# Earlier projection of the next super-block, query tiles gathered two blocks ahead, and the max-row DMAs issued from the ScalarE queue

A Trainium2 kernel in raw Bass, reviewed for correctness before it was run.

## The reference

~~~python
import numpy as np
import jax
import jax.numpy as jnp
def _softmax(x, axis=-1):
    return jax.nn.softmax(x, axis=axis)
def _gelu(x):
    return jax.nn.gelu(x, approximate=True)
def _silu(x):
    return jax.nn.silu(x)
def _sigmoid(x):
    return jax.nn.sigmoid(x)
def _layernorm(x, axis=-1, eps=1e-05):
    m = jnp.mean(x, axis=axis, keepdims=True)
    v = jnp.var(x, axis=axis, keepdims=True)
    return (x - m) / jnp.sqrt(v + eps)
def _scatter_add(tgt, idx, src, axis=0):
    return tgt.at[idx].add(src)
def _segment_sum(src, seg, n):
    return jax.ops.segment_sum(src, seg, n)
kernel_name = 'mk_seq_postln_d1_jaxref_r4_6c9aba'
def setup_inputs(seed: int=0):
    np.random.seed(seed)
    _w = jnp.asarray
    def _L0_attn_setup():
        import jax, jax.numpy as jnp
        import numpy as np
        D_MODEL = 256
        N_HEADS = 16
        N_GROUPS = 4
        CONTEXT_LEN = 128
        D_H = D_MODEL // N_HEADS
        GROUP_SIZE = N_HEADS // N_GROUPS
        B, S = (4, 512)
        key = jax.random.key(seed)
        ks = jax.random.split(key, 9)
        s = 0.02
        return {'x': jax.random.normal(ks[0], (B, S, D_MODEL), dtype=jnp.float32), 'Wq': jax.random.normal(ks[1], (D_MODEL, D_MODEL), dtype=jnp.float32) * s, 'bq': jax.random.normal(ks[2], (D_MODEL,), dtype=jnp.float32) * s, 'Wk': jax.random.normal(ks[3], (D_MODEL, N_GROUPS * D_H), dtype=jnp.float32) * s, 'bk': jax.random.normal(ks[4], (N_GROUPS * D_H,), dtype=jnp.float32) * s, 'Wv': jax.random.normal(ks[5], (D_MODEL, N_GROUPS * D_H), dtype=jnp.float32) * s, 'bv': jax.random.normal(ks[6], (N_GROUPS * D_H,), dtype=jnp.float32) * s, 'Wo': jax.random.normal(ks[7], (D_MODEL, D_MODEL), dtype=jnp.float32) * s, 'bo': jax.random.normal(ks[8], (D_MODEL,), dtype=jnp.float32) * s}
    _L0_attn_in = _L0_attn_setup()
    def _L0_ffn_setup():
        import jax, jax.numpy as jnp
        import numpy as np
        DIM = 256
        def _reference_tuple_inner(x, W_r, W_k, W_v, mu_r, mu_k):
            B, T, C = x.shape
            x_prev = jnp.concatenate([jnp.zeros((B, 1, C), x.dtype), x[:, :-1, :]], axis=1)
            xr = mu_r * x + (1.0 - mu_r) * x_prev
            xk = mu_k * x + (1.0 - mu_k) * x_prev
            r = jax.nn.sigmoid(jnp.einsum('btc,dc->btd', xr, W_r))
            k = jnp.einsum('btc,dc->btd', xk, W_k)
            k_act = jnp.square(jax.nn.relu(k))
            out = r * jnp.einsum('btc,dc->btd', k_act, W_v)
            new_state = x[:, -1, :]
            return (out, new_state)
        key = jax.random.key(seed)
        ks = jax.random.split(key, 6)
        B, T, C = (8, 512, DIM)
        x = jax.random.normal(ks[0], (B, T, C), dtype=jnp.float32)
        s = 1.0 / np.sqrt(C)
        W_r = jax.random.uniform(ks[1], (C, C), jnp.float32, -s, s)
        W_k = jax.random.uniform(ks[2], (C, C), jnp.float32, -s, s)
        W_v = jax.random.uniform(ks[3], (C, C), jnp.float32, -s, s)
        mu_r = jax.random.uniform(ks[4], (C,), jnp.float32)
        mu_k = jax.random.uniform(ks[5], (C,), jnp.float32)
        return {'x': x, 'W_r': W_r, 'W_k': W_k, 'W_v': W_v, 'mu_r': mu_r, 'mu_k': mu_k}
    _L0_ffn_in = _L0_ffn_setup()
    _d = {'L0_attn_x': _L0_attn_in['x'], 'L0_attn_Wq': _L0_attn_in['Wq'], 'L0_attn_bq': _L0_attn_in['bq'], 'L0_attn_Wk': _L0_attn_in['Wk'], 'L0_attn_bk': _L0_attn_in['bk'], 'L0_attn_Wv': _L0_attn_in['Wv'], 'L0_attn_bv': _L0_attn_in['bv'], 'L0_attn_Wo': _L0_attn_in['Wo'], 'L0_attn_bo': _L0_attn_in['bo'], 'L0_ffn_W_r': _L0_ffn_in['W_r'], 'L0_ffn_W_k': _L0_ffn_in['W_k'], 'L0_ffn_W_v': _L0_ffn_in['W_v'], 'L0_ffn_mu_r': _L0_ffn_in['mu_r'], 'L0_ffn_mu_k': _L0_ffn_in['mu_k']}
    _x0 = _d['L0_attn_x']
    _d['L0_attn_x'] = jax.random.normal(jax.random.fold_in(jax.random.key(seed), 1), (1, 4096, 256), dtype=_x0.dtype)
    del _x0
    return _d
def reference(L0_attn_x, L0_attn_Wq, L0_attn_bq, L0_attn_Wk, L0_attn_bk, L0_attn_Wv, L0_attn_bv, L0_attn_Wo, L0_attn_bo, L0_ffn_W_r, L0_ffn_W_k, L0_ffn_W_v, L0_ffn_mu_r, L0_ffn_mu_k):
    def _L0_attn_ref(x, Wq, bq, Wk, bk, Wv, bv, Wo, bo):
        import jax, jax.numpy as jnp
        import numpy as np
        D_MODEL = 256
        N_HEADS = 16
        N_GROUPS = 4
        CONTEXT_LEN = 128
        D_H = D_MODEL // N_HEADS
        GROUP_SIZE = N_HEADS // N_GROUPS
        B, S = (4, 512)
        b, s = (x.shape[0], x.shape[1])
        q = (x @ Wq + bq).reshape(b, s, N_GROUPS, GROUP_SIZE, D_H)
        q = jnp.transpose(q, (0, 2, 3, 1, 4))
        k = jnp.transpose((x @ Wk + bk).reshape(b, s, N_GROUPS, D_H), (0, 2, 1, 3))
        v = jnp.transpose((x @ Wv + bv).reshape(b, s, N_GROUPS, D_H), (0, 2, 1, 3))
        scores = jnp.einsum('bghqd,bgkd->bghqk', q, k) / jnp.sqrt(jnp.float32(D_H))
        i = jnp.arange(s)
        j = jnp.arange(s)
        upper = (i - CONTEXT_LEN)[:, None] >= j[None, :]
        lower = i[:, None] < j[None, :]
        mask = upper | lower
        scores = jnp.where(mask, jnp.float32(-1000000000.0), scores)
        att = jax.nn.softmax(scores, axis=-1)
        out = jnp.einsum('bghqk,bgkd->bghqd', att, v)
        out = jnp.transpose(out, (0, 3, 1, 2, 4)).reshape(b, s, D_MODEL)
        return out @ Wo + bo
    def _L0_ffn_ref(x, W_r, W_k, W_v, mu_r, mu_k):
        import jax, jax.numpy as jnp
        import numpy as np
        DIM = 256
        def _reference_tuple_inner(x, W_r, W_k, W_v, mu_r, mu_k):
            B, T, C = x.shape
            x_prev = jnp.concatenate([jnp.zeros((B, 1, C), x.dtype), x[:, :-1, :]], axis=1)
            xr = mu_r * x + (1.0 - mu_r) * x_prev
            xk = mu_k * x + (1.0 - mu_k) * x_prev
            r = jax.nn.sigmoid(jnp.einsum('btc,dc->btd', xr, W_r))
            k = jnp.einsum('btc,dc->btd', xk, W_k)
            k_act = jnp.square(jax.nn.relu(k))
            out = r * jnp.einsum('btc,dc->btd', k_act, W_v)
            new_state = x[:, -1, :]
            return (out, new_state)
        return _reference_tuple_inner(x, W_r, W_k, W_v, mu_r, mu_k)[0]
    x = L0_attn_x
    x = _layernorm(x + _L0_attn_ref(x, L0_attn_Wq, L0_attn_bq, L0_attn_Wk, L0_attn_bk, L0_attn_Wv, L0_attn_bv, L0_attn_Wo, L0_attn_bo), axis=-1)
    x = _layernorm(x + _L0_ffn_ref(x, L0_ffn_W_r, L0_ffn_W_k, L0_ffn_W_v, L0_ffn_mu_r, L0_ffn_mu_k), axis=-1)
    return x
_drawn_inputs = setup_inputs
def setup_inputs(seed=0):
    import zlib
    import numpy as np
    out = dict(_drawn_inputs(seed))
    spreads = {}
    factors = {'L0_attn_Wq': 8.0,
     'L0_attn_bq': 8.0,
     'L0_attn_Wk': 8.0,
     'L0_attn_bk': 8.0,
     'L0_attn_Wv': 5.693,
     'L0_attn_bv': 8.0,
     'L0_attn_Wo': 4.586,
     'L0_attn_bo': 2.925,
     'L0_ffn_W_r': 3.18,
     'L0_ffn_mu_r': 6.398}
    for name, (base, spread) in spreads.items():
        noise = np.random.default_rng([zlib.crc32(name.encode()), seed]).standard_normal(out[name].shape)
        drawn = base * np.exp(spread * noise) if base else spread * noise
        out[name] = jnp.asarray(drawn.astype(out[name].dtype))
    for name, factor in factors.items():
        out[name] = (out[name] * factor).astype(out[name].dtype)
    return out
~~~

## The kernel before

This version passed the check below.

Parts that the change does not touch are left out, as marked.

~~~python
from contextlib import ExitStack
import concourse.bass as bass
from concourse import mybir
F32 = mybir.dt.float32
BF16 = mybir.dt.bfloat16
ALU = mybir.AluOpType
ACT = mybir.ActivationFunctionType
AX_X = mybir.AxisListType.X
P = 128
HEADS = 16
GROUPS = 4
HPG = HEADS // GROUPS
WINDOW = 128
BLK = 128
SUB = 32
NSUB = BLK // SUB
TILE_KEYS = WINDOW + SUB
SB_BLKS = 4
SB = SB_BLKS * BLK
NTILE = GROUPS * NSUB
TPB = 3
NMAXB = -(-NTILE // TPB)
NSCORE = 2 * GROUPS
PARTS = 3
Q_PART = (0, 0, 0, 1, 1, 2)
K_PART = (0, 1, 2, 0, 1, 0)
NREP = len(Q_PART)
VCOL = 32
MASKED = -1e30
EPS = 1e-5
def attention_channel_mix(nc, x, Wq, bq, Wk, bk, Wv, bv, Wo, bo, W_r, W_k, W_v, mu_r, mu_k, out):
    S, D = x.shape[1], x.shape[2]
    DH = D // HEADS
    DKV = GROUPS * DH
    DC = D // P
    NBLK = S // BLK
    NSB = S // SB
    QCH = D // P
    NCH = QCH + 1
    ROWS = NREP * DH
    SCALE = float(DH) ** -0.5
# ... lines 42 to 45 left out
    q_dram = nc.dram_tensor("q_parts", [2, PARTS, SB_BLKS, QCH, P, BLK], BF16, kind="Internal").ap()
    k_dram = nc.dram_tensor("k_parts", [PARTS, DKV, S], BF16, kind="Internal").ap()
    SPILLS = 16 * (PARTS * QCH + 1)
    STACKS = 16 * 2 * NREP
    MAX_IN = 16 * HPG
    N_CONST = 8
    N_SMALL = 16 * (QCH * P // DH + 7)
    with ExitStack() as ctx:
        def sb(name, shape, dt=F32):
            return ctx.enter_context(nc.sbuf_tensor(name, shape, dt))
        def bank(name, dt=F32):
            return ctx.enter_context(nc.psum_tensor(name, [P, 512], dt))
        def sem(name):
            return ctx.enter_context(nc.semaphore(name))
# ... lines 60 to 183 left out
        def later(t, n):
            return not isinstance(t, int) or t >= n
        def at(j, par, d):
            return (j + d) % SB_BLKS, par ^ ((j + d) // SB_BLKS & 1)
        def stored(s, j):
# ... lines 189 to 194 left out
        def run(eng, start, step, tail=None):
# ... lines 196 to 204 left out
            for j in range(SB_BLKS, SB_BLKS + 3):
                step(NSB - 1, j, 1, project=False, maxima=False, scores=False)
            if tail:
                tail()
        def behind(t, j, scores, n):
            return later(t, n) and (scores or j - n < SB_BLKS)
        @block.sync
        def _(sp):
            def load_x(s):
                sp.dma_start(x_in[:, :, :], x_sb[s]).then_inc(s_x, 16)
            def spill_q(s, par, m):
                sp.wait_ge(s_lo, s * NCH + m + 1)
                sp.nop(nofuse=True)
                for a in range(PARTS):
                    sp.dma_start(q_dram[par, a, :, m].rearrange("j p t -> p j t"),
                                 parts[:, m, a, :].rearrange("p (j t) -> p j t", t=BLK)).then_inc(s_spill, 16)
            def spill_k(s):
                sp.wait_ge(s_lo, s * NCH + NCH)
                sp.nop(nofuse=True)
                sp.dma_start(k_dram[:, :, bass.ds(s * SB, SB)].rearrange("a p t -> p a t"),
                             parts[0:DKV, QCH]).then_inc(s_spill, 16)
            def stack_q(s, par, rep):
                if rep == 0:
                    sp.wait_ge(s_spill, s * SPILLS + 16 * PARTS * QCH)
                    sp.nop(nofuse=True)
                    if later(s, 2):
                        sp.wait_ge(s_score, scored(s * SB_BLKS - SB_BLKS - 1, NSCORE - 1))
                        sp.nop(nofuse=True)
                sp.dma_start(qs[rep * DH:(rep + 1) * DH, par].rearrange("d j (m x) g t -> d (j m) (x g t)", m=QCH),
                             q_dram[par, Q_PART[rep]].rearrange("j m (d y) t -> d (j m) (y t)", d=DH)
                             ).then_inc(s_stack, 16)
            def stack_k(s, par, rep):
                if rep == 0:
                    sp.wait_ge(s_spill, s * SPILLS + SPILLS)
                    sp.nop(nofuse=True)
                src = k_dram[K_PART[rep]].rearrange("(g d) t -> d g t", d=DH)
                if not later(s, 1):
                    sp.dma_start(ks[rep * DH:(rep + 1) * DH, par, :, WINDOW:], src[:, :, 0:SB]).then_inc(s_stack, 16)
                else:
                    sp.dma_start(ks[rep * DH:(rep + 1) * DH, par],
                                 src[:, :, bass.ds(s * SB - WINDOW, WINDOW + SB)]).then_inc(s_stack, 16)
            def max_in(t, j, par):
                sp.wait_ge(s_maxrow, t + 1)
                sp.nop(nofuse=True)
                for h in range(HPG):
                    sp.dma_start(qs[ROWS:ROWS + PARTS, par, j, h].rearrange("a g t -> a (g t)"),
                                 max_rows[0:PARTS * NTILE, j % 2, h * SUB:(h + 1) * SUB]).then_inc(s_maxin, 16)
            def store(t, buf):
                sp.wait_ge(s_out, t + 1)
                sp.nop(nofuse=True)
                sp.dma_start(out_blk[t], out_t[:, buf]).then_inc(s_store[buf], 16)
            def start():
                load_x(0)
                sp.dma_start(wq_raw[:, :, :], Wq.rearrange("(c p) n -> p c n", p=P)).then_inc(s_wqkv, 16)
                sp.dma_start(wqkv[:, :, D:D + DKV], Wk.rearrange("(c p) n -> p c n", p=P)).then_inc(s_wqkv, 16)
                sp.dma_start(wqkv[:, :, D + DKV:], Wv.rearrange("(c p) n -> p c n", p=P)).then_inc(s_wqkv, 16)
                sp.dma_start(wo[:, :, :], Wo.rearrange("(c p) n -> p c n", p=P)).then_inc(s_wo, 16)
                for n, w in enumerate((W_r, W_k, W_v)):
                    sp.dma_start(w_raw[:, n], w.rearrange("(c p) n -> p c n", p=P)).then_inc(s_wffn, 16)
                sp.wait_ge(s_const, N_CONST)
                sp.nop(nofuse=True)
                for h in range(1, HPG):
                    sp.dma_start(edge_f[h * SUB:(h + 1) * SUB], edge_f[0:SUB]).then_inc(s_edge, 16)
                    sp.dma_start(first_f[h * SUB:(h + 1) * SUB], first_f[0:SUB]).then_inc(s_edge, 16)
                for m in range(QCH):
                    spill_q(0, 0, m)
                for rep in range(NREP):
                    stack_q(0, 0, rep)
                spill_k(0)
                for rep in range(NREP):
                    stack_k(0, 0, rep)
                max_in(0, 0, 0)
            def step(s, j, par, project, maxima, scores):
                t = s * SB_BLKS + j
                if project and j == 0:
                    sp.wait_ge(s_xtr, s * DC + DC)
                    sp.nop(nofuse=True)
                    sp.wait_ge(s_xbo, s + 1)
                    sp.nop(nofuse=True)
                    load_x(s + 1)
                if project and j == 1:
                    for m in range(QCH):
                        spill_q(s + 1, 1 - par, m)
                    for rep in range(NREP // 2):
                        stack_q(s + 1, 1 - par, rep)
                if project and j == 2:
                    for rep in range(NREP // 2, NREP):
                        stack_q(s + 1, 1 - par, rep)
                    spill_k(s + 1)
                    for rep in range(NREP):
                        stack_k(s + 1, 1 - par, rep)
                if behind(t, j, scores, 3):
                    store(t - 3, (j - 3) % 2)
                if maxima:
                    jn, pn = at(j, par, 1)
                    max_in(t + 1, jn, pn)
            def tail():
                for buf in range(2):
                    sp.wait_ge(s_store[buf], 16 * (NBLK // 2) + 1)
                    sp.nop(nofuse=True)
            run(sp, start, step, tail)
        @block.gpsimd
        def _(pool):
            def x_plus_bo(s, par):
                pool.wait_ge(s_x, s * 16 + 16)
                nc.gpsimd.tensor_tensor(x_bo[:, par], x_in[:, :, :],
                                        bo_b[:, :].unsqueeze(1).to_broadcast([P, SB_BLKS, D]), ALU.add).then_inc(s_xbo, 1)
            def rest_of(s, m):
                pool.wait_ge(s_hi, s * NCH + m + 1)
                nc.gpsimd.tensor_tensor(rest[:, m], proj[:, m], parts[:, m, 0], ALU.subtract).then_inc(s_rest, 1)
            def mask(t, i, buf):
                pool.wait_ge(s_exp, scored(t, i))
                pool.nop(nofuse=True)
                v = probs[:, buf, i].rearrange("p (h q) -> p h q", q=BLK)
                sign = 1 if i % 2 else -1
                nc.gpsimd.affine_select(out=v, in_=v, compare_op=ALU.is_ge if i % 2 else ALU.is_gt, fill=0.0,
                                        base=0, pattern=[[0, HPG], [sign, BLK]],
                                        channel_multiplier=-sign).then_inc(s_prob, 1)
            def rstd(u, var, out_, ready, steps, done):
                pool.wait_ge(ready, u * steps + steps)
                nc.gpsimd.tensor_tensor(out_[:, :], var[:, :], minus_half[:, :], ALU.pow).then_inc(done, 1)
            def start():
                nc.gpsimd.memset(ident[:, :], 0.0).then_inc(s_const, 1)
                nc.gpsimd.memset(edge_f[0:SUB], 0.0).then_inc(s_const, 1)
                nc.gpsimd.memset(first_f[0:SUB], 0.0).then_inc(s_const, 1)
                nc.gpsimd.memset(minus_half[:, :], -0.5).then_inc(s_const, 1)
                pool.wait_ge(s_const, 4)
                nc.gpsimd.affine_select(out=ident[:, :], in_=ident[:, :], compare_op=ALU.not_equal, fill=1.0, base=0,
                                        pattern=[[-1, P]], channel_multiplier=1).then_inc(s_ident, 1)
                nc.gpsimd.affine_select(out=edge_f[0:SUB, 0], in_=edge_f[0:SUB, 0], compare_op=ALU.is_gt, fill=MASKED,
                                        base=0, pattern=[[1, SUB]], channel_multiplier=-1).then_inc(s_const, 1)
                nc.gpsimd.affine_select(out=edge_f[0:SUB, 1], in_=edge_f[0:SUB, 1], compare_op=ALU.is_ge, fill=MASKED,
                                        base=0, pattern=[[-1, SUB]], channel_multiplier=1).then_inc(s_const, 1)
                nc.gpsimd.affine_select(out=first_f[0:SUB], in_=first_f[0:SUB], compare_op=ALU.is_ge, fill=MASKED,
                                        base=-WINDOW, pattern=[[SUB, NSUB], [1, TILE_KEYS]],
                                        channel_multiplier=0).then_inc(s_const, 1)
                pool.wait_ge(s_const, 7)
                nc.gpsimd.affine_select(out=first_f[0:SUB, :, WINDOW:], in_=first_f[0:SUB, :, WINDOW:],
                                        compare_op=ALU.is_ge, fill=MASKED, base=0, pattern=[[0, NSUB], [-1, SUB]],
                                        channel_multiplier=1).then_inc(s_const, 1)
                pool.wait_ge(s_small, N_SMALL)
                x_plus_bo(0, 0)
                for m in range(NCH):
                    rest_of(0, m)
            def step(s, j, par, project, maxima, scores):
                t = s * SB_BLKS + j
                if behind(t, j, scores, 3):
                    rstd(t - 3, var2, rstd2, s_ln2, 3, s_rstd2)
                for i in range(NSCORE):
                    if scores and (i % 2 or later(t, 1)):
                        mask(t, i, j % 2)
                    if i == 2 and behind(t, j, scores, 2):
                        u, un = (j - 2) % 2, t - 2
                        pool.wait_ge(s_x2t, un + 1)
                        if later(un, 1):
                            pool.wait_ge(s_x2p, un)
                        nc.gpsimd.tensor_tensor(diff[:, :, :], x2_t[:, u, :, 1:], x2_t[:, u, :, 0:BLK],
                                                ALU.subtract).then_inc(s_diff, 1)
                    if i == 5 and behind(t, j, scores, 2):
                        pool.wait_ge(s_relu, t - 1)
                        nc.gpsimd.tensor_tensor(act_k[:, :, :], relu_k[:, :, :], relu_k[:, :, :],
                                                ALU.mult).then_inc(s_act_k, 1)
                    if project and j == 1 and i in (2, 4, 6):
                        rest_of(s + 1, i // 2 - 1)
                    if project and j == 2 and i == 0:
                        if later(s, 1):
                            pool.wait_ge(s_y1, s * SB_BLKS)
                        x_plus_bo(s + 1, 1 - par)
                if behind(t, j, scores, 1):
                    rstd(t - 1, var1, rstd1, s_ln1, 3, s_rstd1)
            run(pool, start, step)
        @block.scalar
        def _(act):
            def x_t_copy(s, c):
                act.wait_ge(s_xtr, s * DC + c + 1)
                if later(s, 1):
                    act.wait_ge(s_proj, s * NCH)
                nc.scalar.copy(x_t[:, c], proj_ps[:, 0:SB]).then_inc(s_xt, 1)
            def proj_copy(s, m):
                act.wait_ge(s_proj, s * NCH + m + 1)
                if later(s, 1):
                    act.wait_ge(s_lo, s * NCH - NCH + m + 1)
                    if m == QCH:
                        act.wait_ge(s_vtr, s)
                nc.scalar.activation(proj[:, m], proj_ps[:, 0:SB], ACT.Identity,
                                     bias=bias_qkv[:, m:m + 1]).then_inc(s_pcp, 1)
            def max_row_copy(t, j):
                act.wait_ge(s_maxtr, t + 1)
                if later(t, 2):
                    act.wait_ge(s_maxin, t * MAX_IN - MAX_IN)
                nc.scalar.copy(max_rows[0:PARTS * NTILE, j % 2],
                               max_ps[0][0:PARTS * NTILE, 0:P // 2].bitcast(BF16)).then_inc(s_maxrow, 1)
            def exps(t, i, buf):
                act.wait_ge(s_score, scored(t, i))
                if i <= 1 and later(t, 2):
                    act.wait_ge(s_av, t - 1)
                nc.scalar.activation(probs[:, buf, i], score_ps[i % 2][:, :], ACT.Exp, scale=SCALE).then_inc(s_exp, 1)
            def start():
                bq_v = bq.rearrange("(g m h d o) -> m h g d o", g=GROUPS, m=QCH, d=DH, o=1)
                step_d = P // DH
                for m in range(QCH):
                    for hg in range(step_d):
                        act.dma_start(bias_qkv[hg:hg + step_d * (DH - 1) + 1:step_d, m:m + 1],
                                      bq_v[m, hg // GROUPS, hg % GROUPS]).then_inc(s_small, 16)
                act.dma_start(bias_qkv[0:DKV, QCH:], bk.rearrange("(p c) -> p c", c=1)).then_inc(s_small, 16)
                act.dma_start(bias_qkv[DKV:P, QCH:], bv.rearrange("(p c) -> p c", c=1)).then_inc(s_small, 16)
                for w, vec in enumerate((mu_r, mu_k)):
                    for c in range(DC):
                        act.dma_start(mu[:, w, c:c + 1], vec[c * P:(c + 1) * P].rearrange("(p o) -> p o", o=1)).then_inc(s_small, 16)
                act.dma_start(bo_b[:, :], bo.rearrange("(o n) -> o n", o=1).to_broadcast([P, D])).then_inc(s_small, 16)
                x_t_copy(0, 0)
                x_t_copy(0, 1)
                act.wait_ge(s_small, N_SMALL)
                for m in range(NCH):
                    proj_copy(0, m)
                for n in range(3):
                    for c in range(DC):
                        act.wait_ge(s_wtr, DC * n + c + 1)
                        nc.scalar.copy(w_t[:, n, c], (gen0, gen1)[c][:, 0:D]).then_inc(s_wcp, 1)
                max_row_copy(0, 0)
            def step(s, j, par, project, maxima, scores):
                t = s * SB_BLKS + j
                for i in range(NSCORE):
                    if scores and (i % 2 or later(t, 1)):
                        exps(t, i, j % 2)
                    if project and j == 0 and i in (3, 4):
                        x_t_copy(s + 1, i - 3)
                    if project and j == 0 and i == 6:
                        proj_copy(s + 1, 0)
                    if project and j == 1 and i in (0, 2):
                        proj_copy(s + 1, i // 2 + 1)
                    if i == 1 and behind(t, j, scores, 2):
                        act.wait_ge(s_x2tr, t - 1)
                        if later(t, 4):
                            act.wait_ge(s_mix, (t - 3) * 4)
                        nc.scalar.copy(x2_t[:, (j - 2) % 2, :, 1:],
                                       gen0[:, 0:DC * BLK].rearrange("p (c q) -> p c q", q=BLK)).then_inc(s_x2t, 1)
                    if i == 3 and maxima:
                        max_row_copy(t + 1, j + 1)
                    if i == 3 and behind(t, j, scores, 1):
                        act.wait_ge(s_av, t)
                        nc.scalar.copy(att_t[:, :], av_ps[:, :]).then_inc(s_att_t, 1)
                    if i == 4 and behind(t, j, scores, 2):
                        act.wait_ge(s_r, t - 1)
                        nc.scalar.activation(tanh_r[:, :], gen1[:, 0:D], ACT.Tanh, scale=0.5).then_inc(s_tanh, 1)
                        act.wait_ge(s_k, t - 1)
                        nc.scalar.activation(relu_k[:, :, :], gen0[:, 0:DC * BLK].rearrange("p (c q) -> p c q", q=BLK),
                                             ACT.Relu).then_inc(s_relu, 1)
                    if i == 5 and behind(t, j, scores, 1):
                        act.wait_ge(s_ctr, t)
                        nc.scalar.copy(att_c[:, :, :],
                                       gen0[:, 0:D].rearrange("p (c q) -> p c q", q=BLK)).then_inc(s_att_c, 1)
            run(act, start, step)
        @block.vector
        def _(dve):
            def hi(s, m):
                dve.wait_ge(s_pcp, s * NCH + m + 1)
                if later(s, 1):
                    dve.wait_ge(s_spill, s * SPILLS)
                nc.vector.tensor_copy(parts[:, m, 0], proj[:, m]).then_inc(s_hi, 1)
            def mid_lo(s, m):
                dve.wait_ge(s_rest, s * NCH + m + 1)
                nc.vector.tensor_copy(parts[:, m, 1], rest[:, m]).then_inc(s_mid, 1)
                dve.wait_ge(s_mid, s * NCH + m + 1)
                nc.vector.tensor_tensor(parts[:, m, 2], rest[:, m], parts[:, m, 1], ALU.subtract).then_inc(s_lo, 1)
            def val_copy(s, par):
                dve.wait_ge(s_vtr, s + 1)
                if later(s, 2):
                    dve.wait_ge(s_av, s * SB_BLKS - 3)
                nc.vector.tensor_copy(vals[:, par, :, :, 0:DH],
                                      proj_ps[:, 0:SB].rearrange("p (j x g d) -> p j x g d", x=2, g=GROUPS, d=DH)[:, :, 1]
                                      ).then_inc(s_val, 1)
            def tile_q(t, s, j, par):
                if j == 0:
                    dve.wait_ge(s_stack, s * STACKS + STACKS)
                nc.vector.tensor_copy(q_tiles[:, j % 2].rearrange("r n (h q) -> r n h q", q=SUB),
                                      qs[0:ROWS, par, j].rearrange("r h g (n q) -> r (g n) h q", q=SUB)
                                      ).then_inc(s_tiles, 1)
            def tile_max(t, i):
                n = min(TPB, NTILE - TPB * i)
                dve.wait_ge(s_maxsc, t * NMAXB + i + 1)
                nc.vector.tensor_reduce(neg_max[:, TPB * i:TPB * i + n],
                                        max_ps[i % 2][:, 0:n * TILE_KEYS].rearrange("p (n k) -> p n k", k=TILE_KEYS),
                                        AX_X, ALU.max, negate=True).then_inc(s_max, 1)
            def cut_max(t, j):
                mp = max_parts[:, j % 2]
# ... lines 491 to 498 left out
            def moments(u, y, y_done, stats, mv, var, done):
                dve.wait_ge(y_done, u + 1)
                nc.vector.bn_stats(stats[:, :], y[:, :]).then_inc(done, 1)
                dve.wait_ge(done, u * 3 + 1)
                dve.nop(nofuse=True)
                nc.vector.bn_aggr(mv[:, :], stats[:, :]).then_inc(done, 1)
                dve.wait_ge(done, u * 3 + 2)
                nc.vector.tensor_scalar(var[:, :], mv[:, 1:2], EPS, None, ALU.add).then_inc(done, 1)
            def start():
                dve.wait_ge(s_wqkv, 48)
                for c in range(DC):
                    for m in range(QCH):
# ... lines 511 to 513 left out
                        ).then_inc(s_wqp, 1)
                nc.vector.memset(ks[ROWS:P], 1.0).then_inc(s_zero, 1)
                nc.vector.memset(ks[0:ROWS, 0, :, 0:WINDOW], 0.0).then_inc(s_zero, 1)
                nc.vector.memset(vals[:, :, :, :, DH:DH + 1], 1.0).then_inc(s_zero, 1)
                nc.vector.memset(vals[:, :, :, :, DH + 1:], 0.0).then_inc(s_zero, 1)
# ... lines 519 to 522 left out
                nc.vector.tensor_copy(ident_b[:, :], ident[:, :]).then_inc(s_masks, 1)
                for m in range(NCH):
                    hi(0, m)
                    if m:
                        mid_lo(0, m - 1)
                mid_lo(0, NCH - 1)
                val_copy(0, 0)
                dve.wait_ge(s_edge, 16 * 2 * (HPG - 1))
                for n in range(TPB):
                    nc.vector.tensor_copy(edge_mask[:, n], edge_f[:, :, :]).then_inc(s_masks, 1)
                nc.vector.tensor_copy(first_mask[:, :, :], first_f[:, :, :]).then_inc(s_masks, 1)
                tile_q(0, 0, 0, 0)
                for i in range(NMAXB):
                    tile_max(0, i)
                cut_max(0, 0)
            def step(s, j, par, project, maxima, scores):
                t = s * SB_BLKS + j
                f1, f2, f3 = (behind(t, j, scores, n) for n in (1, 2, 3))
                jv, pv = at(j, par, -1)
                u2 = (j - 2) % 2
                for i in range(NSCORE):
                    if maxima and i == 0:
                        jn, pn = at(j, par, 1)
                        tile_q(t + 1, s if j < SB_BLKS - 1 else s + 1, jn, pn)
                    if maxima and i < NMAXB // 2:
                        tile_max(t + 1, 2 * i)
                        tile_max(t + 1, 2 * i + 1)
                    if i == 0 and f2:
                        dve.wait_ge(s_rstd1, t - 1)
                        if later(t, 4):
                            dve.wait_ge(s_x2tr, t - 3)
                            dve.wait_ge(s_y2, t - 3)
                        nc.vector.tensor_scalar(x2[:, u2], y1[:, :], mv1[:, 0:1], rstd1[:, 0:1],
                                                ALU.subtract, ALU.mult).then_inc(s_x2, 1)
                        if later(t, 3):
                            dve.wait_ge(s_x2t, t - 2)
                            nc.vector.tensor_copy(x2_t[:, u2, :, 0:1],
                                                  x2_t[:, 1 - u2, :, BLK:BLK + 1]).then_inc(s_x2p, 1)
                    if i == 1 and f3:
                        dve.wait_ge(s_rstd2, t - 2)
                        if later(t, 5):
                            dve.wait_ge(s_store[(j - 3) % 2], stored(s, j))
                        nc.vector.tensor_scalar(out_t[:, (j - 3) % 2], y2[:, :], mv2[:, 0:1], rstd2[:, 0:1],
                                                ALU.subtract, ALU.mult).then_inc(s_out, 1)
                    if project and j == 1 and i in (1, 3, 5, 7):
                        if i > 1:
                            mid_lo(s + 1, i // 2 - 1)
                        if i < 7:
                            hi(s + 1, i // 2)
                    if project and j == 1 and i == 6:
                        val_copy(s + 1, 1 - par)
                    if i == 2 and f2:
                        dve.wait_ge(s_diff, t - 1)
                        for w in range(2):
                            if later(t, 3):
                                dve.wait_ge(s_k if w else s_r, t - 2)
                            for c in range(DC):
                                nc.vector.scalar_tensor_tensor(
                                    out=mix[:, w, c], in0=diff[:, c], scalar=mu[:, w, c:c + 1],
                                    in1=x2_t[:, u2, c, 0:BLK], op0=ALU.mult, op1=ALU.add).then_inc(s_mix, 1)
                    if i == 4 and f1:
                        dve.wait_ge(s_atr, t)
                        acc = gen1[:, :].rearrange("p (h g v) -> p h g v", h=HPG, v=VCOL)
                        rc = recip[:, :].rearrange("p (h g v) -> p h g v", h=HPG, v=1)
                        nc.vector.reciprocal(rc, acc[:, :, :, DH:DH + 1]).then_inc(s_recip, 1)
                        dve.wait_ge(s_recip, t)
                        if later(t, 2):
                            dve.wait_ge(s_ctr, t - 1)
                        nc.vector.tensor_tensor(att[:, :].rearrange("p (g h v) -> p h g v", g=GROUPS, v=DH),
                                                acc[:, :, :, 0:DH], rc.to_broadcast([P, HPG, GROUPS, DH]),
                                                ALU.mult).then_inc(s_att, 1)
                    if i == 2 and maxima:
                        cut_max(t + 1, j + 1)
                    if i == 6 and f2:
                        dve.wait_ge(s_v, t - 1)
                        dve.wait_ge(s_tanh, t - 1)
                        nc.vector.scalar_tensor_tensor(out=gated[:, :], in0=tanh_r[:, :], scalar=1.0,
                                                       in1=gen1[:, 0:D], op0=ALU.add, op1=ALU.mult).then_inc(s_gated, 1)
                        dve.wait_ge(s_gated, t - 1)
                        nc.vector.scalar_tensor_tensor(out=y2[:, :], in0=gated[:, :], scalar=0.5,
                                                       in1=x2[:, u2], op0=ALU.mult, op1=ALU.add).then_inc(s_y2, 1)
                        moments(t - 2, y2, s_y2, stats2, mv2, var2, s_ln2)
                    if i == 7 and f1:
                        dve.wait_ge(s_wo_ps, t)
                        if not later(t, 5):
                            dve.wait_ge(s_xbo, 1)
                        else:
                            dve.wait_ge(s_xbo, s + 1 if j else s)
                        nc.vector.tensor_tensor(y1[:, :], gen0[:, 0:D], x_bo[:, pv, jv], ALU.add).then_inc(s_y1, 1)
                        moments(t - 1, y1, s_y1, stats1, mv1, var1, s_ln1)
            run(dve, start, step)
        @block.tensor
        def _(pe):
            def x_turn(s, c):
                if c == 0:
                    pe.wait_ge(s_x, s * 16 + 16)
                    if later(s, 1):
                        pe.wait_ge(s_val, s)
                else:
                    pe.wait_ge(s_xt, s * DC + 1)
                for b in range(SB_BLKS):
                    ins = nc.tensor.transpose(proj_ps[:, b * BLK:(b + 1) * BLK], x_in[:, b, c * P:(c + 1) * P],
                                              ident[:, :])
                ins.then_inc(s_xtr, 1)
            def project_chunk(s, m):
                if m == 0:
                    pe.wait_ge(s_xt, s * DC + DC)
                else:
                    pe.wait_ge(s_pcp, s * NCH + m)
                for c in range(DC):
                    ins = nc.tensor.matmul(proj_ps[:, 0:SB], wqkv[:, c, m * P:(m + 1) * P], x_t[:, c],
                                           start=(c == 0), stop=(c == DC - 1))
                ins.then_inc(s_proj, 1)
            def v_turn(s):
                pe.wait_ge(s_pcp, s * NCH + NCH)
                for b in range(SB_BLKS):
                    ins = nc.tensor.transpose(proj_ps[:, b * BLK:(b + 1) * BLK],
                                              proj[:, QCH, b * BLK:(b + 1) * BLK], ident[:, :])
                ins.then_inc(s_vtr, 1)
            def max_scores(t, j, par, i):
                if i == 0:
                    pe.wait_ge(s_tiles, t + 1)
                    if later(t, 1):
                        pe.wait_ge(s_maxrow, t)
                elif i >= 2 or later(t, 1):
                    pe.wait_ge(s_max, t * NMAXB + i - 1)
# ... lines 649 to 670 left out
            def score(t, j, par, i):
                g = i // 2
                if i == 0 or (i == 1 and not later(t, 1)):
                    pe.wait_ge(s_maxin, t * MAX_IN + MAX_IN)
                if later(t, 1):
                    pe.wait_ge(s_exp, scored(t, i) - 2)
# ... lines 677 to 679 left out
                nc.tensor.matmul(score_ps[i % 2][:, :].rearrange("p (h q) -> p h q", q=BLK),
                                 ks[0:ROWS + PARTS, par, g, k0:k0 + BLK], qs[0:ROWS + PARTS, par, j, :, g, :],
                                 start=True, stop=True).then_inc(s_score, 1)
            def values(t, j, par):
                pe.wait_ge(s_prob, scored(t, NSCORE - 1))
# ... lines 685 to 687 left out
                for half in halves:
                    jk, pk = at(j, par, half - 1)
                    for g in range(GROUPS):
                        ins = nc.tensor.matmul(av_ps[g * VCOL:(g + 1) * VCOL, :], vals[:, pk, jk, g, :],
                                               probs[:, j % 2, 2 * g + half], start=(half == halves[0]),
                                               stop=(half == 1), skip_group_check=True)
                ins.then_inc(s_av, 1)
            def start():
                pe.wait_ge(s_ident, 1)
                x_turn(0, 0)
                x_turn(0, 1)
                pe.wait_ge(s_wqkv, 48)
                pe.wait_ge(s_wqp, DC * QCH)
                for m in range(NCH):
                    project_chunk(0, m)
                v_turn(0)
                pe.wait_ge(s_wffn, 48)
# ... lines 705 to 719 left out
            def step(s, j, par, project, maxima, scores):
                t = s * SB_BLKS + j
                f1, f2 = (behind(t, j, scores, n) for n in (1, 2))
                jn, pn = at(j, par, 1)
                jv, pv = at(j, par, -1)
                u2 = (j - 2) % 2
                for i in range(NSCORE):
                    if scores and (i % 2 or later(t, 1)):
                        score(t, j, par, i)
                    if maxima and i < NMAXB // 2:
                        max_scores(t + 1, jn, pn, 2 * i)
                        max_scores(t + 1, jn, pn, 2 * i + 1)
                    if project and j == 0 and i in (3, 4):
                        x_turn(s + 1, i - 3)
                    if project and j == 0 and i == 6:
                        project_chunk(s + 1, 0)
                    if project and j == 1 and i in (0, 2):
                        project_chunk(s + 1, i // 2 + 1)
                    if project and j == 1 and i == 4:
                        v_turn(s + 1)
                    if i == 1 and f2:
                        pe.wait_ge(s_x2, t - 1)
                        for c in range(DC):
                            ins = nc.tensor.transpose(gen0[:, c * BLK:(c + 1) * BLK], x2[:, u2, c * P:(c + 1) * P],
                                                      ident[:, :])
                        ins.then_inc(s_x2tr, 1)
                    if i == 2 and f1:
                        values(t - 1, jv, pv)
                    if i == 3 and f2:
                        pe.wait_ge(s_mix, (t - 2) * 4 + 2)
                        if later(t, 3):
# ... lines 751 to 762 left out
                    if i == 4 and f1:
                        pe.wait_ge(s_att_t, t)
                        if f2:
                            pe.wait_ge(s_tanh, t - 1)
                        for h in range(HPG):
                            ins = nc.tensor.transpose(gen1[:, h * P:(h + 1) * P], att_t[:, h * BLK:(h + 1) * BLK],
                                                      ident[:, :])
# ... lines 770 to 795 left out
_INS = ['L0_attn_x', 'L0_attn_Wq', 'L0_attn_bq', 'L0_attn_Wk', 'L0_attn_bk', 'L0_attn_Wv', 'L0_attn_bv', 'L0_attn_Wo',
        'L0_attn_bo', 'L0_ffn_W_r', 'L0_ffn_W_k', 'L0_ffn_W_v', 'L0_ffn_mu_r', 'L0_ffn_mu_k']
def kernel(**inputs):
# ... lines 799 to 803 left out
    for name in _INS:
        a = np.ascontiguousarray(inputs[name])
        arrays[f"in_{name}"] = a
        args.append(nc.dram_tensor(f"in_{name}", a.shape, mybir.dt.from_np(a.dtype), kind="ExternalInput").ap())
    shape = inputs['L0_attn_x'].shape
    args.append(nc.dram_tensor("out_0", shape, F32, kind="ExternalOutput").ap())
# ... lines 810 to 813 left out
~~~

## The change

The change spreads the next super-block's preparation over earlier steps, so that its spills and stacks finish well before the first block needs them. Transposes, projections and the hi/mid/lo split move into step `j == 0` (the last `mid_lo` into `j == 1`), the value copy and all spills and stacks into step `j == 1`. `tile_q` runs two blocks ahead, so TensorE no longer waits for it at the start of a step. `max_in` moves from the sync queue to ScalarE's queue, behind the copy that produces its rows, so it no longer queues behind spills and stores.

~~~diff
--- before.py
+++ after.py
@@ -242,14 +242,8 @@
                     sp.dma_start(ks[rep * DH:(rep + 1) * DH, par, :, WINDOW:], src[:, :, 0:SB]).then_inc(s_stack, 16)
                 else:
                     sp.dma_start(ks[rep * DH:(rep + 1) * DH, par],
                                  src[:, :, bass.ds(s * SB - WINDOW, WINDOW + SB)]).then_inc(s_stack, 16)
-            def max_in(t, j, par):
-                sp.wait_ge(s_maxrow, t + 1)
-                sp.nop(nofuse=True)
-                for h in range(HPG):
-                    sp.dma_start(qs[ROWS:ROWS + PARTS, par, j, h].rearrange("a g t -> a (g t)"),
-                                 max_rows[0:PARTS * NTILE, j % 2, h * SUB:(h + 1) * SUB]).then_inc(s_maxin, 16)
             def store(t, buf):
                 sp.wait_ge(s_out, t + 1)
                 sp.nop(nofuse=True)
                 sp.dma_start(out_blk[t], out_t[:, buf]).then_inc(s_store[buf], 16)
@@ -272,9 +266,8 @@
                     stack_q(0, 0, rep)
                 spill_k(0)
                 for rep in range(NREP):
                     stack_k(0, 0, rep)
-                max_in(0, 0, 0)
             def step(s, j, par, project, maxima, scores):
                 t = s * SB_BLKS + j
                 if project and j == 0:
                     sp.wait_ge(s_xtr, s * DC + DC)
@@ -284,21 +277,15 @@
                     load_x(s + 1)
                 if project and j == 1:
                     for m in range(QCH):
                         spill_q(s + 1, 1 - par, m)
-                    for rep in range(NREP // 2):
-                        stack_q(s + 1, 1 - par, rep)
-                if project and j == 2:
-                    for rep in range(NREP // 2, NREP):
+                    for rep in range(NREP):
                         stack_q(s + 1, 1 - par, rep)
                     spill_k(s + 1)
                     for rep in range(NREP):
                         stack_k(s + 1, 1 - par, rep)
                 if behind(t, j, scores, 3):
                     store(t - 3, (j - 3) % 2)
-                if maxima:
-                    jn, pn = at(j, par, 1)
-                    max_in(t + 1, jn, pn)
             def tail():
                 for buf in range(2):
                     sp.wait_ge(s_store[buf], 16 * (NBLK // 2) + 1)
                     sp.nop(nofuse=True)
@@ -363,10 +350,10 @@
                     if i == 5 and behind(t, j, scores, 2):
                         pool.wait_ge(s_relu, t - 1)
                         nc.gpsimd.tensor_tensor(act_k[:, :, :], relu_k[:, :, :], relu_k[:, :, :],
                                                 ALU.mult).then_inc(s_act_k, 1)
-                    if project and j == 1 and i in (2, 4, 6):
-                        rest_of(s + 1, i // 2 - 1)
+                    if project and j == 0 and i >= 5:
+                        rest_of(s + 1, i - 5)
                     if project and j == 2 and i == 0:
                         if later(s, 1):
                             pool.wait_ge(s_y1, s * SB_BLKS)
                         x_plus_bo(s + 1, 1 - par)
@@ -393,8 +380,13 @@
                 if later(t, 2):
                     act.wait_ge(s_maxin, t * MAX_IN - MAX_IN)
                 nc.scalar.copy(max_rows[0:PARTS * NTILE, j % 2],
                                max_ps[0][0:PARTS * NTILE, 0:P // 2].bitcast(BF16)).then_inc(s_maxrow, 1)
+            def max_in(t, j, par):
+                act.wait_ge(s_maxrow, t + 1)
+                for h in range(HPG):
+                    act.dma_start(qs[ROWS:ROWS + PARTS, par, j, h].rearrange("a g t -> a (g t)"),
+                                 max_rows[0:PARTS * NTILE, j % 2, h * SUB:(h + 1) * SUB]).then_inc(s_maxin, 16)
             def exps(t, i, buf):
                 act.wait_ge(s_score, scored(t, i))
                 if i <= 1 and later(t, 2):
                     act.wait_ge(s_av, t - 1)
@@ -421,27 +413,28 @@
                     for c in range(DC):
                         act.wait_ge(s_wtr, DC * n + c + 1)
                         nc.scalar.copy(w_t[:, n, c], (gen0, gen1)[c][:, 0:D]).then_inc(s_wcp, 1)
                 max_row_copy(0, 0)
+                max_in(0, 0, 0)
             def step(s, j, par, project, maxima, scores):
                 t = s * SB_BLKS + j
                 for i in range(NSCORE):
                     if scores and (i % 2 or later(t, 1)):
                         exps(t, i, j % 2)
-                    if project and j == 0 and i in (3, 4):
-                        x_t_copy(s + 1, i - 3)
-                    if project and j == 0 and i == 6:
-                        proj_copy(s + 1, 0)
-                    if project and j == 1 and i in (0, 2):
-                        proj_copy(s + 1, i // 2 + 1)
+                    if project and j == 0 and i in (2, 3):
+                        x_t_copy(s + 1, i - 2)
+                    if project and j == 0 and i in (4, 5, 6):
+                        proj_copy(s + 1, i - 4)
                     if i == 1 and behind(t, j, scores, 2):
                         act.wait_ge(s_x2tr, t - 1)
                         if later(t, 4):
                             act.wait_ge(s_mix, (t - 3) * 4)
                         nc.scalar.copy(x2_t[:, (j - 2) % 2, :, 1:],
                                        gen0[:, 0:DC * BLK].rearrange("p (c q) -> p c q", q=BLK)).then_inc(s_x2t, 1)
                     if i == 3 and maxima:
                         max_row_copy(t + 1, j + 1)
+                    if i == 4 and maxima:
+                        max_in(t + 1, *at(j, par, 1))
                     if i == 3 and behind(t, j, scores, 1):
                         act.wait_ge(s_av, t)
                         nc.scalar.copy(att_t[:, :], av_ps[:, :]).then_inc(s_att_t, 1)
                     if i == 4 and behind(t, j, scores, 2):
@@ -531,8 +524,9 @@
                 for n in range(TPB):
                     nc.vector.tensor_copy(edge_mask[:, n], edge_f[:, :, :]).then_inc(s_masks, 1)
                 nc.vector.tensor_copy(first_mask[:, :, :], first_f[:, :, :]).then_inc(s_masks, 1)
                 tile_q(0, 0, 0, 0)
+                tile_q(1, 0, 1, 0)
                 for i in range(NMAXB):
                     tile_max(0, i)
                 cut_max(0, 0)
             def step(s, j, par, project, maxima, scores):
@@ -540,11 +534,8 @@
                 f1, f2, f3 = (behind(t, j, scores, n) for n in (1, 2, 3))
                 jv, pv = at(j, par, -1)
                 u2 = (j - 2) % 2
                 for i in range(NSCORE):
-                    if maxima and i == 0:
-                        jn, pn = at(j, par, 1)
-                        tile_q(t + 1, s if j < SB_BLKS - 1 else s + 1, jn, pn)
                     if maxima and i < NMAXB // 2:
                         tile_max(t + 1, 2 * i)
                         tile_max(t + 1, 2 * i + 1)
                     if i == 0 and f2:
@@ -563,14 +554,14 @@
                         if later(t, 5):
                             dve.wait_ge(s_store[(j - 3) % 2], stored(s, j))
                         nc.vector.tensor_scalar(out_t[:, (j - 3) % 2], y2[:, :], mv2[:, 0:1], rstd2[:, 0:1],
                                                 ALU.subtract, ALU.mult).then_inc(s_out, 1)
-                    if project and j == 1 and i in (1, 3, 5, 7):
-                        if i > 1:
-                            mid_lo(s + 1, i // 2 - 1)
-                        if i < 7:
-                            hi(s + 1, i // 2)
-                    if project and j == 1 and i == 6:
+                    if project and j == 0 and i >= 5:
+                        if i > 5:
+                            mid_lo(s + 1, i - 6)
+                        hi(s + 1, i - 5)
+                    if project and j == 1 and i == 0:
+                        mid_lo(s + 1, NCH - 1)
                         val_copy(s + 1, 1 - par)
                     if i == 2 and f2:
                         dve.wait_ge(s_diff, t - 1)
                         for w in range(2):
@@ -601,8 +592,11 @@
                         dve.wait_ge(s_gated, t - 1)
                         nc.vector.scalar_tensor_tensor(out=y2[:, :], in0=gated[:, :], scalar=0.5,
                                                        in1=x2[:, u2], op0=ALU.mult, op1=ALU.add).then_inc(s_y2, 1)
                         moments(t - 2, y2, s_y2, stats2, mv2, var2, s_ln2)
+                    if i == 7 and maxima and (project or j < SB_BLKS - 2):
+                        jn, pn = at(j, par, 2)
+                        tile_q(t + 2, s if j < SB_BLKS - 2 else s + 1, jn, pn)
                     if i == 7 and f1:
                         dve.wait_ge(s_wo_ps, t)
                         if not later(t, 5):
                             dve.wait_ge(s_xbo, 1)
@@ -728,15 +722,13 @@
                         score(t, j, par, i)
                     if maxima and i < NMAXB // 2:
                         max_scores(t + 1, jn, pn, 2 * i)
                         max_scores(t + 1, jn, pn, 2 * i + 1)
-                    if project and j == 0 and i in (3, 4):
-                        x_turn(s + 1, i - 3)
-                    if project and j == 0 and i == 6:
-                        project_chunk(s + 1, 0)
-                    if project and j == 1 and i in (0, 2):
-                        project_chunk(s + 1, i // 2 + 1)
-                    if project and j == 1 and i == 4:
+                    if project and j == 0 and i in (2, 3):
+                        x_turn(s + 1, i - 2)
+                    if project and j == 0 and i in (4, 5, 6):
+                        project_chunk(s + 1, i - 4)
+                    if project and j == 0 and i == 7:
                         v_turn(s + 1)
                     if i == 1 and f2:
                         pe.wait_ge(s_x2, t - 1)
                         for c in range(DC):
~~~

## The check

The check is the build for the chip, then a run in the instruction-level simulator with its race detector on. The run must end, and the outputs must be finite and agree with the reference within bounds. The ways it can end:

A. it passes
B. a data race: two accesses to the same memory (SBUF, PSUM or DRAM) that nothing orders, a PSUM bank conflict among them
C. a semaphore race: a wait that different increments can meet, or an increment or clear that is not ordered with a wait and can change what the wait sees
D. deadlock or hang: instructions wait on each other for ever, whether the build finds the cycle, the simulator stops, or the run times out
E. NaN or inf turns up in an output or on the way
F. wrong values: finite, but they differ from the reference by more than the check allows
G. a read of memory that was never written or still holds another tile's data, or an access out of bounds
H. the build refuses the kernel: no space, an operand or instruction that the hardware rules do not allow, or a check of the builder such as low-precision accumulation
I. the chip stops the program with an error

## The review, before the run

Constants: `SB_BLKS` = 4, `NMAXB` = 6, `NSCORE` = 8, `NCH` = 3, and 8 super-blocks.

**Least trusted: `val_copy` at `project and j == 1 and i == 0`.** It overwrites `vals[:, 1 - par]`, last filled for super-block s-1. The last reader of that buffer is `values` of block 4s, whose first half takes the previous block's values. The guard is `if later(s, 2): dve.wait_ge(s_av, s * SB_BLKS - 3)`. For argument s+1 this asks for `s_av >= 4s + 1`, which is correct and needs `values(4s)`.

TensorE issues `values(t - 1, jv, pv)` at `i == 2`, so `values(4s)` comes in step t = 4s+1, which is j = 1, i = 2. The copy used to sit at i = 6, behind that. Now VectorE waits for it at i = 0 of the same step.

Take s = 1, t = 5:
- VectorE at i = 0 runs `tile_max(6, 0)` and `tile_max(6, 1)`, so `s_max` = 38. It then runs x2 and `mid_lo(2, 2)`, and `val_copy(2, ...)` waits for `s_av >= 5`. `values(3)` in step 4 left `s_av` at 4.
- TensorE at i = 1 runs `max_scores(6, 2)` and `(6, 3)`, which need `s_max` 37 and 38. Both are met, and so is `s_x2`.
- TensorE at i = 2 reaches `max_scores(6, 4)` before `values(4)`. It executes `pe.wait_ge(s_max, t * NMAXB + i - 1)` = 36 + 3 = 39.
- The 39th increment is `tile_max(6, 2)`, which VectorE issues at i = 1, behind the blocked `val_copy`.

VectorE waits for TensorE's `values(4)`, and TensorE waits for VectorE's `tile_max(6, 2)`. Both queues run in program order, and no other engine increments `s_av` or `s_max` in the code shown. The cycle closes. Super-block 0 escapes because `later(1, 2)` is false for `val_copy(1)`.

**Other places checked**
- `q_tiles`: `tile_q(t + 2)` overwrites block t's buffer at step t, i = 7. VectorE waited for every `s_maxsc` of block t in step t-1. Safe.
- `s_tiles`: two increments at start, then one for t+2 per step. `project or j < SB_BLKS - 2` drops exactly the two past the end. `at(j, par, 2)` and the s/s+1 choice agree.
- `max_in` on ScalarE: the `s_maxrow` wait covers the source copy. It also covers the earlier `exps` waits on `s_score`, so the old `qs` max rows have been read. `max_rows` reuse keeps its `s_maxin` wait.
- The missing `nop` after that wait only lets the wait fuse into the first DMA. The other three follow it in the same queue.
- `s_maxin`: 4 × 16 = 64 per block, unchanged. `max_turn(t+1)` follows `score(t)`'s full wait, so two blocks' counts do not mix.
- `proj_ps`: `x_turn`, copy, chunk, copy and `v_turn` are chained by `s_xt`, `s_proj` and `s_pcp`. `val_copy` to the next `x_turn` goes through `s_val`.
- j = 0 chain: projection chunks at i = 4, 5, 6 feed `proj_copy` at the same i. `hi` follows at 5, 6, 7, then `rest_of`, and `mid_lo` one i later. No engine waits there on a later slot of another.
- `proj`, `rest` and `parts` reuse: the `s_lo`, `s_vtr` and `s_spill` waits are kept.
- Spills and stacks in j = 1: `s_spill` is taken at 96 and 112 of each 112. `s_stack` reaches 192 before `tile_q` for j = 0. `stack_q` still waits for the last score of s-1 before overwriting `qs`, and `stack_k` follows it.
- Shapes, dtypes and arithmetic are unchanged. The first five steps look sound, so no race or wrong value should come before the stall.

Chances: A 3%, B 2%, C 1%, D 91%, E 0.5%, F 1%, G 0.5%, H 0.5%, I 0.5%.

Forecast: D.

## The result

The version deadlocked.

~~~text
DeadlockException: Deadlock detected!
simulate(): machine quiescent with 15 timeline(s) still parked — deadlock:
  core 0 I-1552: parked on SemWait { wait: SyncWait { sync_type: semaphore, id: 132, ant_name: Some("s_score"), wait_mode: sem_ge_reg, wait_value: None, wait_reg: Some("Activation_tmp_1528") }, receive_overhead_ns: 8 }
  core 0 I-1554: parked on DeviceAcquire { device: Engine { engine: Activation, component: WAIT_STAGE }, role: OTHER, parts: DeviceParts { mask: 65535, mode: 0 } }
  core 0 I-243: parked on SemWait { wait: SyncWait { sync_type: semaphore, id: 163, ant_name: Some("s_out"), wait_mode: sem_ge_reg, wait_value: None, wait_reg: Some("SP_tmp_240") }, receive_overhead_ns: 0 }
  core 0 I-2603: parked on SemWait { wait: SyncWait { sync_type: semaphore, id: 135, ant_name: Some("s_av"), wait_mode: sem_ge_reg, wait_value: None, wait_reg: Some("DVE_tmp_2600") }, receive_overhead_ns: 7 }
  core 0 I-2605: parked on DeviceAcquire { device: Engine { engine: DVE, component: WAIT_STAGE }, role: OTHER, parts: DeviceParts { mask: 65535, mode: 0 } }
  core 0 I-4271: parked on DeviceAcquire { device: Engine { engine: PE, component: WAIT_STAGE }, role: OTHER, parts: DeviceParts { mask: 65535, mode: 0 } }
  core 0 I-4271: parked on SemWait { wait: SyncWait { sync_type: semaphore, id: 127, ant_name: Some("s_max"), wait_mode: sem_ge_reg, wait_value: None, wait_reg: Some("PE_tmp_4268") }, receive_overhead_ns: 29 }
  core 0 I-4272: parked on DeviceAcquire { device: Engine { engine: PE, component: WAIT_STAGE }, role: OTHER, parts: DeviceParts { mask: 65535, mode: 0 } }
  core 0 I-4273: parked on DeviceAcquire { device: Engine { engine: PE, component: WAIT_STAGE }, role: OTHER, parts: DeviceParts { mask: 65535, mode: 0 } }
  core 0 I-4274: parked on DeviceAcquire { device: Engine { engine: PE, component: WAIT_STAGE }, role: OTHER, parts: DeviceParts { mask: 65535, mode: 0 } }
  core 0 I-4276: parked on DeviceAcquire { device: Engine { engine: PE, component: WAIT_STAGE }, role: OTHER, parts: DeviceParts { mask: 65535, mode: 0 } }
  core 0 I-672: parked on SemWait { wait: SyncWait { sync_type: semaphore, id: 133, ant_name: Some("s_exp"), wait_mode: sem_ge_reg, wait_value: None, wait_reg: Some("Pool_tmp_651") }, receive_overhead_ns: 8 }
  Core 0: DVE waits for PE, PE waits for DVE.
  The program has branches, so an instruction said to be still to come may never run.
[cut]
~~~

## The repair

A later version passed the same check. Against the failing version:

~~~diff
--- before.py
+++ after.py
@@ -555,18 +555,19 @@
                             dve.wait_ge(s_store[(j - 3) % 2], stored(s, j))
                         nc.vector.tensor_scalar(out_t[:, (j - 3) % 2], y2[:, :], mv2[:, 0:1], rstd2[:, 0:1],
                                                 ALU.subtract, ALU.mult).then_inc(s_out, 1)
                     if project and j == 0 and i >= 5:
                         if i > 5:
                             mid_lo(s + 1, i - 6)
                         hi(s + 1, i - 5)
                     if project and j == 1 and i == 0:
                         mid_lo(s + 1, NCH - 1)
+                    if project and j == 1 and i == 3:
                         val_copy(s + 1, 1 - par)
                     if i == 2 and f2:
                         dve.wait_ge(s_diff, t - 1)
                         for w in range(2):
                             if later(t, 3):
                                 dve.wait_ge(s_k if w else s_r, t - 2)
                             for c in range(DC):
                                 nc.vector.scalar_tensor_tensor(
                                     out=mix[:, w, c], in0=diff[:, c], scalar=mu[:, w, c:c + 1],
~~~

## Why

The fault is the new slot of `val_copy`. The change places it under `if project and j == 1 and i == 0:` in VectorE's step, directly after `mid_lo(s + 1, NCH - 1)`. Before the change it stood at `i == 6`. Its guard did not change: `dve.wait_ge(s_av, s * SB_BLKS - 3)`.

Take s = 1, j = 1, so t = 5. `val_copy(2, ...)` asks for `s_av` >= 2 * 4 - 3 = 5. Each `values` call increments `s_av` once. Steps 1 to 4 issue `values(0)` to `values(3)`, which leaves it at 4. The fifth increment is `values(4)`, issued in step 5 itself.

VectorE's order in that step, from the start:
- i = 0: `tile_max(6, 0)`, `tile_max(6, 1)`, the `x2` work, `mid_lo(2, 2)`, then `val_copy` and its wait.
- i = 1: `tile_max(6, 2)` and `tile_max(6, 3)`.

TensorE's order in the same step:
- i = 0 and 1: scores, `max_scores(6, 0)` to `(6, 3)`, and the `x2` transposes.
- i = 2: `score`, then `max_scores(6, 4)`, then `max_scores(6, 5)`, then `values(t - 1, jv, pv)`, which is `values(4)`.

`max_scores(6, 4)` executes `pe.wait_ge(s_max, t * NMAXB + i - 1)` with 6 * 6 + 4 - 1 = 39. VectorE has supplied 36 + 2 = 38. The 39th increment is `tile_max(6, 2)`, which stands behind the blocked `val_copy`. The `values(4)` that would free `val_copy` stands behind the blocked `max_scores(6, 4)`. So VectorE waits for TensorE and TensorE waits for VectorE.

The message agrees. DVE is parked on `s_av`, PE on `s_max`, and the tool prints "DVE waits for PE, PE waits for DVE."

The other parked waits fit as followers:
- ScalarE is parked on `s_score`. TensorE has issued the score of i = 2 but cannot reach that of i = 3.
- Pool is parked on `s_exp`, because `mask` for i = 3 needs that exponential.
- The sync engine is parked on `s_out`. `store` waits for the `out_t` write that VectorE issues at i = 1, behind `val_copy`.

The repair leaves `mid_lo(s + 1, NCH - 1)` at i = 0 and moves only `val_copy` under `if project and j == 1 and i == 3:`. All six `tile_max` calls of the step are issued at i = 0, 1 and 2. By the time VectorE reaches the `s_av` wait, it has issued every `s_max` increment that TensorE needs before `values`. TensorE then passes `max_scores(6, 4)`, which needs 39, and `max_scores(6, 5)`, which needs 40, and issues `values(4)`.

This cures the fault. The wait and its threshold are kept, so the `vals` buffer is still protected, and only the position in VectorE's order differs. The rest of the change stays in the version that passed: `max_in` on ScalarE, `tile_q` two blocks ahead, the earlier projection, and the moved spills and stacks. None of it caused the stall.

The evidence does not settle which trip stalled. The thresholds are held in registers (`DVE_tmp_2600`, `PE_tmp_4268`) and their values are not printed. Part of `run` and of `max_scores` is left out. Step 5 is the first such step by the count above, given that super-block 0 is traced with integer `s`, so that `later(1, 2)` is false there. No run shows whether i = 1 or i = 2 would also work (not run).

## On a chip

It would hang on a chip as well, because the cycle lies in the kernel's own semaphore waits and program order. The Trainium skill, page "Debugging Trainium Hangs", lists an unsatisfiable set of semaphore waits as a cause of kernel hangs, and its page "TensorE: Matmul & The Clock Gate" says matmuls stay in program order, so `values` cannot pass the blocked `max_scores`. No chip run is shown.

## The review in hindsight

The review named both the case and the place. The deciding step was to ask not only whether the guard's threshold was correct, but where its producer stands in TensorE's order: "so `values(4s)` comes in step t = 4s+1, which is j = 1, i = 2."

It then checked what TensorE needs before reaching that point: "TensorE at i = 2 reaches `max_scores(6, 4)` before `values(4)`." With 39 wanted and 38 supplied, the 39th increment had to come from `tile_max(6, 2)`, behind the blocked copy. The tool's `s_av` and `s_max` parkings match both ends.

Nothing in the repaired version's pass contradicts the places it called safe. That version keeps the `max_in` move, the two-ahead `tile_q` and the j = 0 chain, and it passed with the race detector on.

The exact trip, t = 5, rests on how the left-out part of `run` starts the loop. The tool's message does not print it.

## What to carry to other kernels

When a step that waits is moved earlier in one engine's queue, find the producer it waits for and list everything that producer's engine must get through first. If any of that needs an increment which the moved engine issues after the new position, the two engines deadlock, even though the wait's threshold is still correct. Check it with the thresholds of the first trip on which the guard is active, since a peeled or guarded first trip can pass.
